# A change to a kernel

A Trainium2 kernel in raw Bass. Each change is traced through the code before it is run; then its result is given, and at the end why.

## The inputs

From the reference program:

~~~python
kernel_name = 'mk_recurrent_d1_jaxref_r8_5989d0'
_drawn_inputs = setup_inputs
def setup_inputs(seed: int=0):
    np.random.seed(seed)
    _w = jnp.asarray
    def _L0_attn_setup():
        import jax, jax.numpy as jnp
        import numpy as np
        import math
        B, S, DM = (1, 256, 512)
        H, HKV, HD = (32, 8, 128)
        EPS = 1e-06
        NEG_INF = -1e+30
        def _alibi_slopes(n_heads: int) -> np.ndarray:
            start = 2 ** (-2 ** (-(math.log2(n_heads) - 3)))
            return np.array([start * start ** i for i in range(n_heads)], dtype=np.float32)
        def _rmsnorm(t, w):
            tf = t.astype(jnp.float32)
            inv = jax.lax.rsqrt(jnp.mean(tf * tf, axis=-1, keepdims=True) + EPS)
            return (tf * inv * w).astype(t.dtype)
        key = jax.random.key(seed)
        ks = jax.random.split(key, 5)
        std = 0.02
        return {'x': jax.random.normal(ks[0], (B, S, DM), dtype=jnp.float32), 'Wq': jax.random.normal(ks[1], (H * HD, DM), dtype=jnp.float32) * std, 'Wk': jax.random.normal(ks[2], (HKV * HD, DM), dtype=jnp.float32) * std, 'Wv': jax.random.normal(ks[3], (HKV * HD, DM), dtype=jnp.float32) * std, 'Wo': jax.random.normal(ks[4], (H * HD, DM), dtype=jnp.float32).T * (std / math.sqrt(2 * 32)), 'q_norm_w': jnp.ones((HD,), dtype=jnp.float32), 'k_norm_w': jnp.ones((HD,), dtype=jnp.float32)}
    _L0_attn_in = _L0_attn_setup()
    def _L0_ffn_setup():
        import jax, jax.numpy as jnp
        import numpy as np
        ALPHA = 32
        R = 16
        SCALING = ALPHA / R
        key = jax.random.key(seed)
        k1, k2, k3, k4 = jax.random.split(key, 4)
        B_, S, D = (4, 256, 512)
        H, r, O = (8, R, 512)
        x = jax.random.normal(k1, (B_, S, D), dtype=jnp.float32)
        A = jax.random.normal(k2, (H, r, D), dtype=jnp.float32) * 0.02
        Bm = jax.random.normal(k3, (H, O, r), dtype=jnp.float32) * 0.02
        Wr = jax.random.normal(k4, (H, D), dtype=jnp.float32) * 0.02
        br = jnp.zeros((H,), dtype=jnp.float32)
        return {'x': x, 'A': A, 'B': Bm, 'Wr': Wr, 'br': br}
    _L0_ffn_in = _L0_ffn_setup()
    _d = {'L0_attn_x': _L0_attn_in['x'], 'L0_attn_Wq': _L0_attn_in['Wq'], 'L0_attn_Wk': _L0_attn_in['Wk'], 'L0_attn_Wv': _L0_attn_in['Wv'], 'L0_attn_Wo': _L0_attn_in['Wo'], 'L0_attn_q_norm_w': _L0_attn_in['q_norm_w'], 'L0_attn_k_norm_w': _L0_attn_in['k_norm_w'], 'L0_ffn_A': _L0_ffn_in['A'], 'L0_ffn_B': _L0_ffn_in['B'], 'L0_ffn_Wr': _L0_ffn_in['Wr'], 'L0_ffn_br': _L0_ffn_in['br']}
    _x0 = _d['L0_attn_x']
    _d['L0_attn_x'] = jax.random.normal(jax.random.fold_in(jax.random.key(seed), 1), (2, 512, 512), dtype=_x0.dtype)
    del _x0
    return _d
def setup_inputs(seed=0):
    import zlib
    import numpy as np
    out = dict(_drawn_inputs(seed))
    spreads = {'L0_attn_q_norm_w': (1.0, 0.6), 'L0_attn_k_norm_w': (1.0, 0.6), 'L0_ffn_br': (0.0, 0.8)}
    factors = {'L0_attn_Wq': 8.0,
     'L0_attn_Wk': 8.0,
     'L0_attn_Wv': 8.0,
     'L0_attn_Wo': 8.0,
     'L0_ffn_A': 8.0,
     'L0_ffn_B': 8.0,
     'L0_ffn_Wr': 8.0}
    for name, (base, spread) in spreads.items():
        noise = np.random.default_rng([zlib.crc32(name.encode()), seed]).standard_normal(out[name].shape)
        drawn = base * np.exp(spread * noise) if base else spread * noise
        out[name] = jnp.asarray(drawn.astype(out[name].dtype))
    for name, factor in factors.items():
        out[name] = (out[name] * factor).astype(out[name].dtype)
    return out
~~~

## The kernel

This version passes the check below. Parts that the changes do not touch are left out, as marked.

~~~python
from contextlib import ExitStack
import numpy as np
import concourse.bass as bass
from concourse import mybir
F32 = mybir.dt.float32
F32R = mybir.dt.float32r
ALU = mybir.AluOpType
ACT = mybir.ActivationFunctionType
AX = mybir.AxisListType
P = 128
BATCH, SEQ, DM = 2, 512, 512
HEADS, GROUPS, HD = 32, 8, 128
HPG = HEADS // GROUPS
QB = SEQ // P
BLOCKS = BATCH * QB
UNITS = GROUPS * BLOCKS
KC = DM // P
# ... lines 18 to 20 left out
QKV = QK + HD
EXPERTS, RANK = 8, 16
LOW = EXPERTS * RANK
AW = 256
FFN_SCALE = 2.0 * EXPERTS
LN_EPS, RMS_EPS = 1e-5, 1e-6
# ... lines 27 to 33 stand in the diff
BY_TURN = QB
EARLY_W = 2
QUAD = 32
QUADS = P // QUAD
C_IDENT = 0
C_DIST = C_IDENT + P
C_SLOPE = C_DIST + SEQ
C_FACTOR = C_SLOPE + HEADS
C_END = C_FACTOR + GROUPS * NORMED
def constants():
# ... lines 44 to 51 left out
    f = np.full((GROUPS, NORMED), math.sqrt(HD))
    f[:, :HPG] = -1.0 / slopes.astype(np.float64).reshape(GROUPS, HPG)
# ... lines 54 to 62 left out
PER_HEAD = counter([HPG] * BLOCKS)
# ... lines 64 to 74 left out
def build(nc, x, wqkv, wo, aw, bt, br, qkw, consts, y):
    with ExitStack() as ctx:
        def sb(name, shape, dt=F32):
# ... lines 78 to 80 left out
        def sem(name):
            return ctx.enter_context(nc.semaphore(name))
# ... lines 83 to 87 left out
        x_sb = sb("x_sb", [BLOCKS, DM])
        xt_hi, xt_lo = (sb(f"xt_{p}", [KC, BLOCKS * P], F32R) for p in ("hi", "lo"))
        w_raw = sb("w_raw", [KC, QKV])
        w_hi, w_lo = (sb(f"w_{p}", [KC, QKV], F32R) for p in ("hi", "lo"))
        wo_raw = sb("wo_raw", [HPG, DM])
        wo_hi, wo_lo = (sb(f"wo_{p}", [HPG, DM], F32R) for p in ("hi", "lo"))
# ... lines 94 to 99 left out
        probs = sb("probs", [HPG, SEQ])
# ... lines 101 to 111 left out
        bt_hi, bt_lo = pt_hi[:, QB - 1, :], pt_lo[:, QB - 1, :]
        o_hi, o_lo = (sb(f"o_{p}", [HPG, P], F32R) for p in ("hi", "lo"))
        acc = sb("acc", [BLOCKS, DM])
        gate = sb("gate", [BLOCKS, DM])
# ... lines 116 to 135 left out
        aw_hi = wo_hi[:, 2:HPG, :].rearrange("p a (b n) -> p (a b) n", b=2)
        aw_lo = wo_lo[:, 2:HPG, :].rearrange("p a (b n) -> p (a b) n", b=2)
        lt_hi = pt_hi[:, 2, :].rearrange("p (a s n) -> p a s n", a=2, s=2)
        lt_lo = pt_lo[:, 2, :].rearrange("p (a s n) -> p a s n", a=2, s=2)
        bt_raw = gate[:, BLOCKS - 1, :]
# ... lines 141 to 147 stand in the diff
        mix_ps = psum("mix_ps", [512])
        mixed_by_head = mix_ps[:, :].rearrange("p (h n) -> p h n", h=HPG)
        mixed_by_quad = mix_ps[:, :].rearrange("p (a h n) -> p h a n", a=QUADS, h=HPG)
        out_ps = psum("out_ps", [512])
        k_ps = qkv_ps[:, 1, 0:HD]
        v_ps = qkv_ps[:, 1, HD:2 * HD]
        x_turn_ps = [turn_ps[:, :], score_ps[:, 2, :]]
        halves = [slice(0, DM // 2), slice(DM // 2, DM)]
        last_mix_ps = [mix_ps[:, 0:2 * P], qkv_ps[:, 0, 0:2 * P]]
        ffn_ps = [mix_ps, out_ps]
        gate_ps = [ffn_ps[b] for b in (0, 1, 0, 1, 0, 1, 1, 0)]
# ... lines 159 to 165 left out
        w_first = [sem(f"w_first{c}") for c in range(KC)]
# ... lines 167 to 183 left out
        ffn_hi_done = sem("ffn_hi_done")
        ffn_lo_done = sem("ffn_lo_done")
        low_done = sem("low_done")
        logits_done = sem("logits_done")
        route_done = sem("route_done")
        route_inv_done = sem("route_inv_done")
        low_scaled = sem("low_scaled")
        low_turned = sem("low_turned")
# ... lines 192 to 198 stand in the diff
        w_hi_done = sem("w_hi_done")
        w_lo_done = sem("w_lo_done")
        w_lo_by_dve = sem("w_lo_by_dve")
        w_lo_by_pool = sem("w_lo_by_pool")
        wo_hi_done = sem("wo_hi_done")
        wo_lo_done = sem("wo_lo_done")
        slope_set = sem("slope_set")
# ... lines 206 to 227 left out
        recip_ready = sem("recip_ready")
        probs_ready = sem("probs_ready")
# ... lines 230 to 248 left out
        def pipeline(eng, slot):
            with eng.Fori(0, GROUPS - 1) as g:
                for t in range(3, BLOCKS + 3):
                    slot(g, t, GROUPS)
            for t in range(3, BY_PE):
                slot(GROUPS - 1, t, 1)
# ... lines 255 to 258 left out
        def by_both(t):
            return t % BLOCKS == W_SLOT - 2
# ... lines 261 to 291 left out
        def _(sp):
            def load_x(t):
                sp.dma_start(x_sb[:, t, :], x[t * P:(t + 1) * P, :]).then_inc(x_loaded[t], 16)
            def load_w(c):
                sp.dma_start(w_raw[:, c, :], wqkv[0:1, :, c * QKV:(c + 1) * QKV].rearrange("a p n -> p (a n)")).then_inc(w_first[c], 16)
            load_x(0)
            load_w(0)
            sp.dma_start(ident, consts[:, C_IDENT:C_DIST]).then_inc(ident_loaded, 16)
            load_x(1)
            for c in range(1, KC):
                load_w(c)
            load_x(2)
            sp.dma_start(aw_raw, aw.rearrange("p (c n) -> p c n", c=KC)).then_inc(ffn_loaded, 16)
            sp.dma_start(cst[:, C_DIST:C_END], consts[:, C_DIST:C_END]).then_inc(small_loaded, 16)
            sp.dma_start(br_sb[:, :], br).then_inc(small_loaded, 16)
            sp.dma_start(qkw_sb[:, :], qkw).then_inc(small_loaded, 16)
            for t in range(3, 6):
                load_x(t)
            sp.dma_start(bt_raw, bt).then_inc(bt_loaded, 16)
            for t in range(6, BLOCKS):
                load_x(t)
            sp.dma_start(wo_raw[:, :, :].rearrange("p c n -> p (c n)"), wo[0:1].rearrange("a p n -> p (a n)")).then_inc(wo_loaded, 16)
            def move(g, t, u):
                i, to = t % QB, moved[t % 2]
                n = (i + 1) * P // 2
                if u is not None:
                    sp.wait_ge(qk_squared_ready, ONE(g, u - BY_TURN, 1))
                    for q in range(QUADS):
                        sp.dma_start(turning_qk[u % 2, q, :, :].rearrange("(k r) n -> r k n", k=QUADS),
                                     qk_squared[q * QUAD:(q + 1) * QUAD, :, :]).then_inc(qk_written, 16)
                for pair in range(2):
                    sp.wait_ge(probs_squared, TWO(g, t, pair + 1))
                    for q in range(QUADS):
                        sp.dma_start(turning[t % 2, q, :, pair * n:(pair + 1) * n].rearrange("(k r) n -> r k n", k=QUADS),
                                     squared[q * QUAD:(q + 1) * QUAD, :, pair, 0:n]).then_inc(probs_written[pair], 16)
                if u is not None:
                    sp.wait_ge(qk_written, QK_WRITTEN(g, u - BY_TURN, 16 * QUADS))
                    sp.dma_start(qk_moved[:, :, :], turning_qk[u % 2, :, :, :].rearrange("q p n -> p q n")).then_inc(qk_moved_ready, 16)
                for pair in range(2):
                    sp.wait_ge(probs_written[pair], WRITTEN(g, t, 16 * QUADS))
                    sp.dma_start(to[:, :, pair, 0:n],
# ... lines 333 to 338 stand in the diff
                sp.wait_ge(wo_lo_done, g * HPG + HPG)
                sp.dma_start(wo_raw[:, 2 * half:2 * half + 2, :].rearrange("p c n -> p (c n)"),
                             wo[bass.ds(g + 1, 1), :, 2 * half * DM:2 * (half + 1) * DM].rearrange("a p n -> p (a n)")).then_inc(wo_loaded, 16)
            def slot(g, t, left):
                if left > 1 and t in (3, 4):
# ... lines 344 to 352 left out
            def load_x_again(blocks):
                if 0 in blocks:
                    sp.wait_ge(kv_ready, ONE(GROUPS - 1, 0, 1))
                if BLOCKS - 1 in blocks:
                    sp.wait_ge(wo_lo_done, GROUPS * HPG)
                for m in blocks:
                    sp.dma_start(x_late[m], x[m * P:(m + 1) * P, :]).then_inc(x_again, 16)
            sp.wait_ge(xt_turned, BLOCKS)
            for t in range(2):
                move(0, t, None)
            slot(0, 2, GROUPS)
            pipeline(sp, slot)
            for t in range(BLOCKS - 2):
                sp.wait_ge(y_ready, t + 1)
                sp.dma_start(y[t * P:(t + 1) * P, :], acc[:, t, :]).then_inc(stored, 16)
            sp.wait_ge(last_y_ready, 1)
            sp.dma_start(y[(BLOCKS - 2) * P:(BLOCKS - 1) * P, :], acc[:, BLOCKS - 2, :]).then_inc(stored, 16)
            for k, cols in enumerate(halves):
                sp.wait_ge(last_y_ready, k + 2)
                sp.dma_start(y[(BLOCKS - 1) * P:BLOCKS * P, cols], acc[:, BLOCKS - 1, cols]).then_inc(stored, 16)
            sp.wait_ge(stored, 16 * (BLOCKS + 1))
        @block.gpsimd
        def _(pool):
# ... lines 376 to 382 left out
            def split_w(group, chunks=range(KC)):
                for c in chunks:
                    pool.wait_ge(w_hi_done, group * KC + (c + 1))
                    nc.gpsimd.tensor_tensor(w_lo[:, c, :], w_raw[:, c, :], w_hi[:, c, :].bitcast(F32),
                                            ALU.subtract).then_inc(w_lo_by_pool, 1)
            def split_first_w(c):
                pool.wait_ge(w_hi_done, c + 1)
                nc.gpsimd.tensor_tensor(w_lo[:, c, :], w_raw[:, c, :], w_hi[:, c, :].bitcast(F32),
                                        ALU.subtract).then_inc(w_lo_done, 1)
            def split_wo(group, heads):
                for h in heads:
                    pool.wait_ge(wo_hi_done, group * HPG + (h + 1))
                    nc.gpsimd.tensor_tensor(wo_lo[:, h, :], wo_raw[:, h, :], wo_hi[:, h, :].bitcast(F32),
                                            ALU.subtract).then_inc(wo_lo_done, 1)
            def inverse_rms(g, u):
# ... lines 398 to 402 left out
                nc.gpsimd.tensor_tensor(inv[:, :], inv_rms[:, :], factor[:, :], ALU.mult).then_inc(inv_ready, 1)
            def turned_lo(g, t):
                for j in range(BY_POOL if by_both(t) else t % QB + 1):
                    pool.wait_ge(pt_hi_ready, PER_KEY_BLOCK(g, t, j + 1))
                    nc.gpsimd.tensor_tensor(by_quad(pt_lo, j), moved_block(t, j), by_quad(pt_hi, j).bitcast(F32),
# ... lines 408 to 419 stand in the diff
                    nc.gpsimd.tensor_tensor(x_late[m], x_late[m], acc[:, m, :], ALU.add).then_inc(rest_ready, 1)
            def slot(g, t, left):
                if t % BLOCKS == W_SLOT:
                    turned_lo(g, t - 2)
                if here(t + 2, left):
                    inverse_rms(g, t + 2)
                if t % BLOCKS == W_SLOT and here(t + 3, left):
                    split_w(g + 1, range(EARLY_W, KC))
# ... lines 428 to 454 left out
            slot(0, 2, GROUPS)
            pipeline(pool, slot)
            end(GROUPS - 1)
        @block.scalar
        def _(act):
            def split_w(group, chunks):
                if 0 in chunks:
                    act.wait_ge(w_loaded, group * 16 * KC)
                for c in chunks:
                    if c < EARLY_W:
                        act.wait_ge(w_left, (group - 1) * EARLY_W + (c + 1))
                    nc.scalar.activation(w_hi[:, c, :], w_raw[:, c, :], ACT.Copy).then_inc(w_hi_done, 1)
            def split_first_w(chunks):
                for c in chunks:
                    act.wait_ge(w_first[c], 16)
                    nc.scalar.activation(w_hi[:, c, :], w_raw[:, c, :], ACT.Copy).then_inc(w_hi_done, 1)
            def split_wo(group, heads):
                act.wait_ge(wo_loaded, group * 32 + 16)
                for h in heads:
                    nc.scalar.activation(wo_hi[:, h, :], wo_raw[:, h, :], ACT.Copy).then_inc(wo_hi_done, 1)
            def turned_x_hi(t):
                act.wait_ge(xt_turned, t + 1)
                nc.scalar.activation(xt_hi[:, :, t * P:(t + 1) * P],
                                     x_turn_ps[t % 2].rearrange("p (c n) -> p c n", c=KC),
                                     ACT.Copy).then_inc(xt_hi_done, 1)
            def route_exp(p):
                act.wait_ge(logits_done, 2 * p + 2)
                for b in range(2):
                    nc.scalar.activation(route[:, b, :], logits[:, b, :], ACT.Exp, bias=logit_max[:, b:b + 1], scale=-1.0,
                                         accum_out=route_sum[:, b:b + 1]).then_inc(route_done, 1)
# ... lines 485 to 500 stand in the diff
                    act.wait_ge(biased_ready, PER_HEAD(g, t, h + 1))
                    nc.scalar.activation(probs[:, h, 0:n], probs[:, h, 0:n], ACT.Exp, bias=neg_max[:, h:h + 1],
                                         scale=-1.0, accum_out=total[:, h:h + 1]).then_inc(exp_ready, 1)
            def normalize_probs(g, t, heads, to=probs):
                n = keys_of(t) * P
                act.wait_ge(recip_ready, TWO(g, t, heads[0] // 2 + 1))
                for h in heads:
                    nc.scalar.activation(to[:, h, 0:n], probs[:, h, 0:n], ACT.Copy,
                                         scale=recip[:, h:h + 1]).then_inc(probs_ready, 1)
            def mixed_hi(g, u, left):
                act.wait_ge(mix_ready, ONE(g, u, 1))
                nc.scalar.activation(o_part(o_hi, u, left), mixed(u, left), ACT.Copy).then_inc(o_hi_ready, 1)
            def last_mixed_hi(g, u, pair):
                act.wait_ge(mix_ready, ONE(g, u, pair + 1))
                nc.scalar.activation(o_hi[:, 2 * pair:2 * pair + 2, :], last_mix_ps[pair].rearrange("p (h n) -> p h n", h=2),
                                     ACT.Copy).then_inc(o_hi_ready, 1)
            def turned_qk_hi(g, u):
# ... lines 518 to 524 left out
                nc.scalar.activation((q_hi[:, :] if ui > 0 else q_full).rearrange("p (h a n) -> p h a n", h=HPG, a=QUADS),
                                     q_turned, ACT.Copy).then_inc(qk_hi_ready, 1)
                if u < BY_TURN:
                    act.wait_ge(qk_turned, TWO(g, u, 2))
                if ui == 0:
                    nc.scalar.activation(k_full[:, :].rearrange("p (a n) -> p a n", a=QUADS), k_turned, ACT.Copy,
                                         scale=both_w[:, :]).then_inc(k_full_ready, 1)
                nc.scalar.activation(ks, k_turned, ACT.Copy, scale=both_w[:, :]).then_inc(qk_hi_ready, 1)
            def square_qk(g, u):
# ... lines 534 to 536 left out
                elif u > BY_TURN:
# ... lines 538 to 542 left out
            def value_hi(g, u):
                nc.scalar.activation(v_hi[:, u // QB % BATCH, u % QB, :], v_ps, ACT.Copy).then_inc(v_hi_ready, 1)
            def moved_hi(g, t):
# ... lines 546 to 548 left out
                for j in range(t % QB + 1):
                    nc.scalar.activation(by_quad(pt_hi, j), moved_block(t, j), ACT.Copy).then_inc(pt_hi_ready, 1)
            def turned_hi(t, n):
                act.wait_ge(probs_turned, last_turns(t) + n + 1)
                if n == 0:
                    act.wait_ge(mix_ready, ONE(GROUPS - 1, t, 0))
                nc.scalar.activation(pt_hi[:, n, :], turn_bank(n), ACT.Copy).then_inc(pt_hi_ready, 1)
            def slot(g, t, left):
                w_due = t % BLOCKS == W_SLOT and here(t + 3, left)
# ... lines 558 to 561 left out
                if t % BLOCKS == W_SLOT:
                    moved_hi(g, t - 2)
                if w_due:
                    split_w(g + 1, range(0, EARLY_W + 1))
                if here(t, left):
                    exponentials(g, t, range(0, HPG))
                if w_due:
# ... lines 569 to 576 stand in the diff
                    act.wait_ge(out_ready, ONE(g, t - 2, 0))
                    split_wo(g + t // BLOCKS, range(0, 2))
                if here(t, left):
                    normalize_probs(g, t, range(2, HPG))
                if wo_due:
                    split_wo(g + t // BLOCKS, range(2, HPG))
# ... lines 583 to 586 left out
            def end(g):
                before, last = BLOCKS - 2, BLOCKS - 1
                exponentials(g, before, range(0, HPG))
                mixed_hi(g, before - 2, 1)
                turned_qk_hi(g, last)
                for pair in range(2):
                    act.wait_ge(probs_written[pair], WRITTEN(g, before, 0))
# ... lines 594 to 600 stand in the diff
                    turned_hi(before, n)
                exponentials(g, last, range(3, HPG))
                normalize_probs(g, last, range(0, 2))
                normalize_probs(g, last, range(2, HPG))
                mixed_hi(g, before, 1)
# ... lines 606 to 611 left out
            split_first_w(range(1, KC))
            turned_x_hi(1)
            act.wait_ge(ffn_loaded, 16)
            act.wait_ge(aw_zeroed, 3)
            nc.scalar.activation(aw_hi[:, :, 0:LOW + EXPERTS], aw_raw[:, :, :], ACT.Copy).then_inc(ffn_hi_done, 1)
# ... lines 617 to 623 stand in the diff
            square_qk(0, 1)
            value_hi(0, 1)
            turned_low_hi(0)
            act.wait_ge(both_w_set, 1)
            turned_qk_hi(0, 0)
            turned_x_hi(4)
# ... lines 630 to 636 stand in the diff
            normalize_probs(0, 0, range(2, HPG))
            turned_low_hi(1)
# ... lines 639 to 649 stand in the diff
            exponentials(0, 1, range(2, HPG))
            normalize_probs(0, 1, range(0, 2))
            turned_qk_hi(0, 2)
            normalize_probs(0, 1, range(2, HPG))
            turned_low_hi(2)
# ... lines 655 to 665 stand in the diff
            end(GROUPS - 1)
        @block.vector
        def _(dve):
            nc.vector.memset(aw_hi[:, 0, :].bitcast(F32), 0.0).then_inc(aw_zeroed, 1)
            nc.vector.memset(aw_hi[:, 1:KC, :].bitcast(F32), 0.0).then_inc(aw_zeroed, 1)
            nc.vector.memset(aw_lo.bitcast(F32), 0.0).then_inc(aw_zeroed, 1)
            for _ in range(LINE_FILL):
                dve.sem_inc(filled, 1)
            def moments_of(t):
# ... lines 675 to 679 left out
                nc.vector.tensor_scalar(var_eps[:, t:t + 1], moments[:, t, 1:2], LN_EPS, None, ALU.add).then_inc(var_done, 1)
            def normalize_x(t):
                dve.wait_ge(rstd_done, t + 1)
                nc.vector.tensor_scalar(x_sb[:, t, :], x_sb[:, t, :], moments[:, t, 0:1], rstd[:, t:t + 1],
                                        ALU.subtract, ALU.mult).then_inc(xn_done, 1)
            def split_first_w(c):
                dve.wait_ge(w_hi_done, c + 1)
                dve.wait_ge(w_lo_done, c)
                nc.vector.tensor_tensor(w_lo[:, c, :], w_raw[:, c, :], w_hi[:, c, :].bitcast(F32),
                                        ALU.subtract).then_inc(w_lo_done, 1)
            def turned_x_lo(t):
                dve.wait_ge(xt_hi_done, t + 1)
                nc.vector.tensor_tensor(xt_lo[:, :, t * P:(t + 1) * P],
                                        x_turn_ps[t % 2].rearrange("p (c n) -> p c n", c=KC),
                                        xt_hi[:, :, t * P:(t + 1) * P].bitcast(F32), ALU.subtract).then_inc(xt_lo_done, 1)
            def router_logits(p):
                dve.wait_ge(low_done, p + 1)
                for b in range(2):
                    nc.vector.tensor_tensor_reduce(logits[:, b, :], low_ps[p % 2][:, b, LOW:LOW + EXPERTS], br_sb[:, :],
                                                   -1.0, HUGE, ALU.add, ALU.min, logit_max[:, b:b + 1]).then_inc(logits_done, 1)
            def scale_low(p):
# ... lines 701 to 703 left out
                for b in range(2):
                    nc.vector.scalar_tensor_tensor(
# ... lines 706 to 708 left out
                        op0=ALU.mult, op1=ALU.mult).then_inc(low_scaled, 1)
            def turned_low_lo(p):
                dve.wait_ge(lt_hi_done, p + 1)
                nc.vector.tensor_tensor(lt_lo[:, p % 2, :, :], lt_ps[p], lt_hi[:, p % 2, :, :].bitcast(F32),
                                        ALU.subtract).then_inc(lt_lo_done, 1)
            def set_slope(g, t):
                if t > 0:
                    dve.wait_ge(biased_ready, PER_HEAD(g, t, 0))
# ... lines 717 to 723 left out
                nc.vector.tensor_copy(factor[:, :], cst[:, bass.ds(col + C_FACTOR, NORMED)]).then_inc(factor_set, 1)
            def bias(g, t, h, at_end=False):
                n = keys_of(t) * P
                by_twos = t > 2 and not at_end and (h >= 2 or has_half(t))
                if not (by_twos and h % 2 == 1):
                    dve.wait_ge(scores_ready, PER_HEAD(g, t, h + (2 if by_twos else 1)))
                    if t > 0 and h % 2 == 0 and not at_end:
                        dve.wait_ge(probs_squared, TWO(g, t - 1, h // 2 + 1))
                    dve.sem_inc(scores_taken, 1)
                nc.vector.tensor_tensor_reduce(
                    probs[:, h, 0:n], score_bank(t, h), cst[:, C_DIST + SEQ - n:C_DIST + SEQ],
                    slope[:, h:h + 1], HUGE, ALU.add, ALU.min, neg_max[:, h:h + 1]).then_inc(biased_ready, 1)
            def reciprocals(g, t, h):
                dve.wait_ge(exp_ready, PER_HEAD(g, t, h + 2))
                nc.vector.reciprocal(recip[:, h:h + 2], total[:, h:h + 2]).then_inc(recip_ready, 1)
            def square_probs(g, t, h):
                n = keys_of(t) * P
                dve.wait_ge(probs_ready, PER_HEAD(g, t, h + 2))
# ... lines 742 to 747 left out
                blocks = squared[:, :, h // 2, :].rearrange("p k (j h n) -> p h j k n", j=QB, h=HPG // 2)
                nc.vector.transpose(blocks[:, :, 0:keys_of(t), :, :],
                                    probs[:, h:h + 2, 0:n].rearrange("p h (j k n) -> p h j k n", k=QUADS, n=QUAD)).then_inc(probs_squared, 1)
            def turned_qk_lo(g, u):
# ... lines 752 to 754 left out
                if ui > 0:
                    dve.wait_ge(qk_hi_ready, TWO(g, u, 1))
                    by_quad_of_head = "p (h a n) -> p h a n"
                    nc.vector.tensor_tensor(q_lo[:, :].rearrange(by_quad_of_head, h=HPG, a=QUADS), q_turned,
                                            q_hi[:, :].bitcast(F32).rearrange(by_quad_of_head, h=HPG, a=QUADS),
                                            ALU.subtract).then_inc(qk_lo_ready, 1)
                dve.wait_ge(qk_hi_ready, TWO(g, u, 2))
                nc.vector.scalar_tensor_tensor(out=k_lo[:, b, ks].rearrange("p (a n) -> p a n", a=QUADS), in0=k_turned,
                                               scalar=both_w[:, :],
                                               in1=k_hi[:, b, ks].bitcast(F32).rearrange("p (a n) -> p a n", a=QUADS),
                                               op0=ALU.mult, op1=ALU.subtract).then_inc(qk_lo_ready, 1)
            def mixed_lo(g, u, left):
                dve.wait_ge(o_hi_ready, ONE(g, u, 1))
                nc.vector.tensor_tensor(o_part(o_lo, u, left), mixed(u, left), o_part(o_hi, u, left).bitcast(F32),
                                        ALU.subtract).then_inc(o_lo_ready, 1)
            def last_mixed_lo(g, u, pair):
                dve.wait_ge(o_hi_ready, ONE(g, u, pair + 1))
                nc.vector.tensor_tensor(o_lo[:, 2 * pair:2 * pair + 2, :], last_mix_ps[pair].rearrange("p (h n) -> p h n", h=2),
                                        o_hi[:, 2 * pair:2 * pair + 2, :].bitcast(F32), ALU.subtract).then_inc(o_lo_ready, 1)
            def square_sums(g, u):
# ... lines 775 to 777 left out
                nc.vector.tensor_reduce(sums[:, :], squares[:, :, :], AX.X, ALU.add).then_inc(sums_ready, 1)
            def value_lo(g, u):
                b, ui = u // QB % BATCH, u % QB
                dve.wait_ge(v_hi_ready, ONE(g, u, 1))
                nc.vector.tensor_tensor(v_lo[:, b, ui, :], v_ps, v_hi[:, b, ui, :].bitcast(F32), ALU.subtract).then_inc(v_lo_ready, 1)
            def normalize_k(g, u):
                dve.wait_ge(inv_ready, ONE(g, u, 1))
                nc.vector.tensor_tensor(qk_norm[:, HPG, :], k_ps, inv[:, HPG:NORMED].broadcast_to([P, HD]),
                                        ALU.mult).then_inc(k_norm_ready, 1)
            def normalize_q(g, u):
                nc.vector.tensor_tensor(qk_norm[:, 0:HPG, :], q_ps(u).rearrange("p (h d) -> p h d", h=HPG),
                                        inv[:, 0:HPG].unsqueeze(2).broadcast_to([P, HPG, HD]), ALU.mult).then_inc(q_norm_ready, 1)
# ... lines 790 to 795 left out
            def split_w(group, chunks):
                for c in chunks:
                    dve.wait_ge(w_hi_done, group * KC + (c + 1))
                    nc.vector.tensor_tensor(w_lo[:, c, :], w_raw[:, c, :], w_hi[:, c, :].bitcast(F32),
                                            ALU.subtract).then_inc(w_lo_by_dve, 1)
            def moved_lo(g, t):
                for j in range(BY_POOL, t % QB + 1):
                    dve.wait_ge(pt_hi_ready, PER_KEY_BLOCK(g, t, j + 1))
                    nc.vector.tensor_tensor(by_quad(pt_lo, j), moved_block(t, j), by_quad(pt_hi, j).bitcast(F32),
                                            ALU.subtract).then_inc(moved_lo_by_dve, 1)
            def turned_lo(t, n):
# ... lines 807 to 817 stand in the diff
                nc.vector.tensor_tensor(acc[:, m, :], out_ps[:, :], acc[:, m, :], ALU.add).then_inc(acc_ready, 1)
            def last_y(m, k, share, cols):
                dve.wait_ge(rest_ready, m - (BLOCKS - 2) + 1)
                dve.wait_ge(out_ready, ONE(GROUPS - 1, BLOCKS - 2, k + 1))
                nc.vector.tensor_tensor(acc[:, m, cols], share, gate[:, m, cols], ALU.mult).then_inc(share_gated, 1)
                dve.wait_ge(share_gated, k + 1)
                nc.vector.tensor_tensor(acc[:, m, cols], acc[:, m, cols], x_late[m][:, cols], ALU.add).then_inc(last_y_ready, 1)
# ... lines 825 to 847 left out
            def slot(g, t, left):
                if t % BLOCKS == W_SLOT:
# ... lines 850 to 857 left out
                    bias(g, t, 2)
                    bias(g, t, 3)
                if (t + 1) % BLOCKS == 0 and here(t + 1, left):
                    set_slope(g, t + 1)
                if here(t + 2, left):
# ... lines 863 to 870 stand in the diff
                    reciprocals(g, t, 2)
                if here(t + 2, left):
                    normalize_q(g, t + 2)
                    square_both(g, t + 2)
                if here(t - 3, left):
                    add_out(g, t - 3)
                if here(t, left):
                    square_probs(g, t, 0)
                if here(t + 1, left):
                    turned_qk_lo(g, t + 1)
                if here(t, left):
# ... lines 882 to 889 stand in the diff
                    bias(g, before, h)
                reciprocals(g, before, 0)
                reciprocals(g, before, 2)
# ... lines 893 to 899 stand in the diff
                mixed_lo(g, before - 1, 1)
                bias(g, last, 3, at_end=True)
                reciprocals(g, last, 0)
                for n in range(keys_of(before)):
                    turned_lo(before, n)
# ... lines 905 to 909 left out
                last_y(before, 0, out_ps[:, :], slice(0, DM))
                for pair in range(2):
                    last_mixed_lo(g, last, pair)
                for k, cols in enumerate(halves):
                    last_y(last, k + 1, score_ps[:, k, 0:DM // 2], cols)
# ... lines 915 to 923 left out
            dve.wait_ge(ffn_hi_done, 1)
            nc.vector.tensor_tensor(aw_lo[:, :, 0:LOW + EXPERTS], aw_raw[:, :, :], aw_hi[:, :, 0:LOW + EXPERTS].bitcast(F32),
                                    ALU.subtract).then_inc(ffn_lo_done, 1)
# ... lines 927 to 931 left out
            nc.vector.tensor_tensor(both_w[:, :], qkw_sb[:, 0:1], qkw_sb[:, 1:2], ALU.mult).then_inc(both_w_set, 1)
            set_factor(0, 0)
            set_slope(0, 0)
            normalize_k(0, 0)
            normalize_q(0, 0)
# ... lines 937 to 943 stand in the diff
            moments_of(4)
            turned_x_lo(3)
            moments_of(5)
            square_sums(0, 1)
            turned_low_lo(0)
# ... lines 949 to 952 left out
            turned_qk_lo(0, 0)
            normalize_k(0, 1)
            normalize_q(0, 1)
            bias(0, 0, 0)
            bias(0, 0, 1)
# ... lines 958 to 963 stand in the diff
            moments_of(6)
            reciprocals(0, 0, 0)
            moments_of(7)
            turned_qk_lo(0, 1)
            reciprocals(0, 0, 2)
            turned_low_lo(1)
            normalize_x(6)
            normalize_x(7)
# ... lines 972 to 980 stand in the diff
            bias(0, 1, 0)
            bias(0, 1, 1)
            scale_low(2)
            router_logits(3)
            bias(0, 1, 2)
            bias(0, 1, 3)
            reciprocals(0, 1, 0)
            scale_low(3)
            turned_qk_lo(0, 2)
            reciprocals(0, 1, 2)
            turned_low_lo(2)
# ... lines 992 to 997 stand in the diff
            normalize_q(0, 3)
            dve.wait_ge(acc_ready, 1)
            slot(0, 2, GROUPS)
            pipeline(dve, slot)
            end(GROUPS - 1)
        @block.tensor
        def _(pe):
# ... lines 1005 to 1008 left out
            def project_q(g, t, c):
                m = t % BLOCKS
                rows = slice(m * P, (m + 1) * P)
                if c == 0:
                    if two_banks(t):
                        pe.wait_ge(q_norm_ready, ONE(g, t - 2, 1))
                    elif t > 0:
# ... lines 1016 to 1018 left out
                if t == 0:
                    pe.wait_ge(w_lo_done, c + 1)
                elif m == 0 and c < EARLY_W:
                    pe.wait_ge(w_lo_by_dve, (g + t // BLOCKS - 1) * EARLY_W + (c + 1))
                elif m == 0:
                    pe.wait_ge(w_lo_by_pool, (g + t // BLOCKS - 1) * (KC - EARLY_W) + (c - EARLY_W + 1))
                last = three(q_ps(t), xt_hi[:, c, rows], xt_lo[:, c, rows], w_hi[:, c, 0:QW], w_lo[:, c, 0:QW], c == 0, c == KC - 1)
                if c == KC - 1:
                    last.then_inc(q_ready, 1)
            def project_kv(g, t, c):
# ... lines 1029 to 1033 left out
                last = three(qkv_ps[:, 1, 0:QKV - QW], xt_hi[:, c, rows], xt_lo[:, c, rows],
                             w_hi[:, c, QW:QKV], w_lo[:, c, QW:QKV], c == 0, c == KC - 1)
                if m == BLOCKS - 1 and c < EARLY_W:
                    last.then_inc(w_left, 1)
                if c == KC - 1:
                    last.then_inc(kv_ready, 1)
            def project(g, t, chunks=range(KC)):
# ... lines 1041 to 1045 left out
                elif two_banks(t):
# ... lines 1047 to 1050 left out
                    for c in range(EARLY_W, KC):
# ... lines 1052 to 1057 left out
            def turn_x(t):
# ... lines 1059 to 1061 left out
                elif t == 5:
                    pe.wait_ge(qk_lo_ready, 1)
                elif t >= 6:
                    pe.wait_ge(qk_lo_ready, t - 4)
                elif t >= 2:
                    pe.wait_ge(xt_lo_done, t - 1)
                for c in range(KC):
                    tr = pe.transpose(x_turn_ps[t % 2][:, c * P:(c + 1) * P], x_sb[:, t, c * P:(c + 1) * P], ident)
                tr.then_inc(xt_turned, 1)
            def low_ranks(p):
# ... lines 1072 to 1078 stand in the diff
                    for c in range(KC):
                        last = three(low_ps[p % 2][:, b, :], xt_hi[:, c, rows], xt_lo[:, c, rows],
                                     aw_hi[:, c, :], aw_lo[:, c, :], c == 0, c == KC - 1)
                last.then_inc(low_done, 1)
            def turn_low(p):
                pe.wait_ge(low_scaled, 2 * p + 2)
                if p == 1:
                    pe.wait_ge(biased_ready, PER_HEAD(0, 0, 3))
                elif p >= 2:
                    pe.wait_ge(biased_ready, PER_HEAD(0, 1, p + 1))
                for b in range(2):
                    tr = pe.transpose(lt_ps[p][:, b, :], low[:, p % 2, b, :], ident)
                tr.then_inc(low_turned, 1)
            def gate_in(t):
                if t == 0:
# ... lines 1094 to 1104 stand in the diff
            def scores(g, t, h):
                n, hs, b = keys_of(t) * P, slice(h * HD, (h + 1) * HD), t // QB % BATCH
                if h == 0:
                    pe.wait_ge(qk_lo_ready, K_AND_Q_LO(g, t + 1, 0))
                    if t % QB == 0:
                        pe.wait_ge(k_full_ready, PER_BATCH(g, t, 1))
                if t < 2:
                    if t > 0 or h >= 2:
                        pe.wait_ge(biased_ready, PER_HEAD(g, t, h - 1))
                    if h == 0:
                        pe.wait_ge(lt_lo_done, t + 1)
                elif h == 0:
                    pe.wait_ge(biased_ready, PER_HEAD(g, t, 0))
                elif h == 3 and not has_half(t):
                    pe.wait_ge(biased_ready, PER_HEAD(g, t, 1))
# ... lines 1120 to 1129 left out
                else:
                    pe.wait_ge(qk_lo_ready, K_AND_Q_LO(g, u, 0))
                for h in range(HPG):
                    tr = pe.transpose(turn_ps[:, h * P:(h + 1) * P], qk_norm[:, h, :], ident)
                tr.then_inc(qk_turned, 1)
# ... lines 1135 to 1141 stand in the diff
                source = probs if t == BLOCKS - 1 else late_probs
                if n == 0:
                    pe.wait_ge(probs_ready, PER_HEAD(GROUPS - 1, t, HPG))
                if t == BY_PE and n == 1:
                    pe.wait_ge(v_lo_ready, ONE(GROUPS - 1, BLOCKS - 1, 1))
                if t == BY_PE and n == 2:
                    pe.wait_ge(qk_lo_ready, K_AND_Q_LO(GROUPS - 1, BLOCKS, 0))
# ... lines 1149 to 1151 left out
            def mix(g, u, left):
# ... lines 1153 to 1156 left out
                for j in range(i + 1):
                    if by_pe(u, left):
                        pe.wait_ge(pt_lo_by_dve, last_turns(u) + j + 1)
                    elif by_both(u) and j >= BY_POOL:
# ... lines 1161 to 1165 left out
            def out(g, u):
                pe.wait_ge(o_lo_ready, ONE(g, u, 1))
                pe.wait_ge(acc_ready, 1 + ONE(g, u - 1, 1))
                for h in range(HPG):
                    if u % BLOCKS == 0:
                        pe.wait_ge(wo_lo_done, (g + u // BLOCKS) * HPG + (h + 1))
# ... lines 1172 to 1184 left out
            def last_out(g, u):
                pe.wait_ge(biased_ready, PER_HEAD(g, u, HPG))
                for pair in range(2):
                    pe.wait_ge(o_lo_ready, ONE(g, u, pair + 1))
                    for k, cols in enumerate(halves):
                        for h in (2 * pair, 2 * pair + 1):
                            last = three(score_ps[:, k, 0:DM // 2], o_hi[:, h, :], o_lo[:, h, :],
# ... lines 1192 to 1234 left out
            project(0, 0, range(2, KC))
# ... lines 1236 to 1239 left out
            project(0, 1, range(2, KC))
# ... lines 1241 to 1255 left out
            project(0, 2, range(2, KC))
# ... lines 1257 to 1271 left out
            project(0, 3, range(2, KC))
# ... lines 1273 to 1280 left out
            slot(0, 2, GROUPS)
            pipeline(pe, slot)
            end(GROUPS - 1)
def kernel(L0_attn_x, L0_attn_Wq, L0_attn_Wk, L0_attn_Wv, L0_attn_Wo, L0_attn_q_norm_w, L0_attn_k_norm_w,
# ... lines 1285 to 1287 left out
    def by_group(w, heads):
        return np.asarray(w).reshape(GROUPS, heads * HD, KC, P).transpose(0, 3, 2, 1)
    wqkv = np.concatenate([by_group(L0_attn_Wq, HPG), by_group(L0_attn_Wk, 1), by_group(L0_attn_Wv, 1)], axis=3)
    wo = np.asarray(L0_attn_Wo).reshape(DM, GROUPS, HPG, HD).transpose(1, 3, 2, 0)
    aw = np.concatenate([np.asarray(L0_ffn_A).reshape(LOW, DM), np.asarray(L0_ffn_Wr)], axis=0)
    aw = aw.reshape(LOW + EXPERTS, KC, P).transpose(2, 1, 0)
    arrays = {
        "x": np.asarray(L0_attn_x).reshape(BLOCKS * P, DM),
        "wqkv": wqkv.reshape(GROUPS, P, KC * QKV),
        "wo": wo.reshape(GROUPS, P, HPG * DM),
        "aw": aw.reshape(P, KC * (LOW + EXPERTS)),
        "bt": np.asarray(L0_ffn_B).transpose(0, 2, 1).reshape(LOW, DM),
# ... lines 1300 to 1306 left out
    y = nc.dram_tensor("y", (BLOCKS * P, DM), F32, kind="ExternalOutput").ap()
    build(nc, *args, y)
    r = run_bass_kernel_spmd(nc, [arrays], core_ids=[0])
    return r.results[0]["y"].reshape(BATCH, SEQ, DM)
~~~

## The check

Each version is built for the chip and then run in the instruction-level simulator with its race detector on. The run must end, and the outputs must be finite and agree with the reference within bounds. A version can fail by a data race, a semaphore race, a deadlock, NaN or inf, wrong values, a read of memory that it has not written, or a refusal by the build. The simulator fills memory that was never written with NaN and refuses most reads of bytes that still belong to an earlier tile.

## Change 1, to the kernel above

~~~diff
--- before.py
+++ after.py
@@ -27,7 +27,7 @@
 MASKED = 1e30
 HUGE = 3e38
 WARMING = 21
-LINE_FILL = 19
+LINE_FILL = 8
 BY_PE = BLOCKS - 2
 W_SLOT = 5
 BY_POOL = 2
@@ -141,7 +141,7 @@
         late_probs = squared[:, :, :, :].rearrange("p k s n -> p k (s n)")
         x_late = [w_raw[:, :, :].rearrange("p c n -> p (c n)")[:, m * DM:(m + 1) * DM] for m in range(BLOCKS - 2)]
         x_late += [wo_raw[:, m, :] for m in range(2)]
-        gate_tanh = [wo_raw[:, 2 + m % 2, :] for m in range(BLOCKS)]
+        gate_tanh = [w_raw[:, m, 0:DM] for m in range(2)]
         qkv_ps = psum("qkv_ps", [2, 512])
         score_ps = psum("score_ps", [3, 512])
         turn_ps = psum("turn_ps", [512])
@@ -192,7 +192,6 @@
         lt_hi_done = sem("lt_hi_done")
         lt_lo_done = sem("lt_lo_done")
         gate_in_done = sem("gate_in_done")
-        gate_in_kept = sem("gate_in_kept")
         gate_tanh_done = sem("gate_tanh_done")
         gate_done = sem("gate_done")
         w_left = sem("w_left")
@@ -333,6 +332,7 @@
                                  turning[t % 2, :, :, pair * n:(pair + 1) * n].rearrange("q p n -> p q n")).then_inc(probs_moved, 16)
             def next_w(g, chunks):
                 sp.wait_ge(kv_ready, ONE(g, 0, 1))
+                sp.wait_ge(gate_done, BLOCKS)
                 for c in chunks:
                     sp.dma_start(w_raw[:, c, :], wqkv[bass.ds(g + 1, 1), :, c * QKV:(c + 1) * QKV].rearrange("a p n -> p (a n)")).then_inc(w_loaded, 16)
             def next_wo(g, half):
@@ -408,12 +408,10 @@
                                             ALU.subtract).then_inc(pt_lo_by_pool, 1)
             def finish_y(m):
                 pool.wait_ge(acc_ready, 1 + ONE(GROUPS - 1, m, 1))
-                pool.wait_ge(gate_done, m + 1)
                 nc.gpsimd.tensor_tensor(acc[:, m, :], acc[:, m, :], gate[:, m, :], ALU.mult).then_inc(gated_ready, 1)
                 pool.wait_ge(gated_ready, m + 1)
                 nc.gpsimd.tensor_tensor(acc[:, m, :], acc[:, m, :], x_late[m], ALU.add).then_inc(y_ready, 1)
             def start_last_y():
-                pool.wait_ge(gate_done, BLOCKS)
                 for k, m in enumerate((BLOCKS - 2, BLOCKS - 1)):
                     nc.gpsimd.tensor_tensor(acc[:, m, :], acc[:, m, :], gate[:, m, :], ALU.mult).then_inc(rest_gated, 1)
                     pool.wait_ge(rest_gated, k + 1)
@@ -485,16 +483,13 @@
             def turned_low_hi(p):
                 act.wait_ge(low_turned, p + 1)
                 nc.scalar.activation(lt_hi[:, p % 2, :, :], lt_ps[p], ACT.Copy).then_inc(lt_hi_done, 1)
-            def keep_gate_in(t):
+            def gate_tangent(t):
                 act.wait_ge(gate_in_done, t + 1)
-                nc.scalar.activation(gate[:, t, :], gate_ps[t][:, :], ACT.Copy, scale=FFN_SCALE / 2).then_inc(gate_in_kept, 1)
-            def gate_tangents(blocks):
-                for m in blocks:
-                    if m == 0:
-                        act.wait_ge(wo_lo_done, GROUPS * HPG)
-                    elif m >= 2:
-                        act.wait_ge(gate_done, m - 1)
-                    nc.scalar.activation(gate_tanh[m], gate[:, m, :], ACT.Tanh).then_inc(gate_tanh_done, 1)
+                if t == 0:
+                    act.wait_ge(w_lo_done, KC)
+                elif t >= 2:
+                    act.wait_ge(gate_done, t - 1)
+                nc.scalar.activation(gate_tanh[t % 2], gate_ps[t][:, :], ACT.Tanh).then_inc(gate_tanh_done, 1)
             def exponentials(g, t, heads):
                 n = keys_of(t) * P
                 for h in heads:
@@ -569,8 +564,6 @@
                     split_w(g + 1, range(EARLY_W + 1, KC))
                 if here(t, left):
                     normalize_probs(g, t, range(0, 2))
-                if left == 1 and t < W_SLOT:
-                    gate_tangents(range(2 * (t - 3), 2 * (t - 3) + 2))
                 if here(t + 1, left):
                     turned_qk_hi(g, t + 1)
                 if wo_due:
@@ -594,7 +587,6 @@
                 normalize_probs(g, before, range(0, 2), late_probs)
                 normalize_probs(g, before, range(2, HPG), late_probs)
                 moved_hi(g, before - 1)
-                gate_tangents(range(4, BLOCKS))
                 exponentials(g, last, range(0, 3))
                 mixed_hi(g, before - 1, 1)
                 for n in range(keys_of(before)):
@@ -617,7 +609,7 @@
             square_qk(0, 0)
             value_hi(0, 0)
             act.wait_ge(bt_loaded, 16)
-            nc.scalar.activation(bt_hi, bt_raw, ACT.Copy).then_inc(ffn_hi_done, 1)
+            nc.scalar.activation(bt_hi, bt_raw, ACT.Copy, scale=FFN_SCALE / 2).then_inc(ffn_hi_done, 1)
             route_exp(0)
             turned_x_hi(2)
             turned_x_hi(3)
@@ -630,7 +622,7 @@
             turned_x_hi(5)
             route_exp(1)
             exponentials(0, 0, range(0, 2))
-            keep_gate_in(0)
+            gate_tangent(0)
             exponentials(0, 0, range(2, HPG))
             normalize_probs(0, 0, range(0, 2))
             turned_qk_hi(0, 1)
@@ -639,11 +631,11 @@
             split_wo(0, range(0, 2))
             square_qk(0, 2)
             value_hi(0, 2)
-            keep_gate_in(1)
+            gate_tangent(1)
             turned_x_hi(6)
             turned_x_hi(7)
-            keep_gate_in(2)
-            keep_gate_in(3)
+            gate_tangent(2)
+            gate_tangent(3)
             route_exp(2)
             exponentials(0, 1, range(0, 2))
             route_exp(3)
@@ -655,11 +647,11 @@
             split_wo(0, range(2, HPG))
             square_qk(0, 3)
             value_hi(0, 3)
-            keep_gate_in(4)
+            gate_tangent(4)
             turned_low_hi(3)
-            keep_gate_in(5)
-            keep_gate_in(6)
-            keep_gate_in(7)
+            gate_tangent(5)
+            gate_tangent(6)
+            gate_tangent(7)
             moved_hi(0, 0)
             slot(0, 2, GROUPS)
             pipeline(act, slot)
@@ -807,11 +799,10 @@
                 dve.wait_ge(pt_hi_ready, PER_KEY_BLOCK(GROUPS - 1, t, n + 1))
                 nc.vector.tensor_tensor(pt_lo[:, n, :], turn_bank(n), pt_hi[:, n, :].bitcast(F32),
                                         ALU.subtract).then_inc(pt_lo_by_dve, 1)
-            def multiply_gate(blocks):
-                for m in blocks:
-                    dve.wait_ge(gate_tanh_done, m + 1)
-                    nc.vector.scalar_tensor_tensor(out=gate[:, m, :], in0=gate_tanh[m], scalar=1.0,
-                                                   in1=gate[:, m, :], op0=ALU.add, op1=ALU.mult).then_inc(gate_done, 1)
+            def multiply_gate(t):
+                dve.wait_ge(gate_tanh_done, t + 1)
+                nc.vector.scalar_tensor_tensor(out=gate[:, t, :], in0=gate_tanh[t % 2], scalar=1.0,
+                                               in1=gate_ps[t][:, :], op0=ALU.add, op1=ALU.mult).then_inc(gate_done, 1)
             def add_out(g, u):
                 m = u % BLOCKS
                 dve.wait_ge(out_ready, ONE(g, u, 1))
@@ -863,8 +854,6 @@
                     value_lo(g, t + 2)
                 if here(t, left):
                     reciprocals(g, t, 0)
-                if left == 1 and t == 4:
-                    multiply_gate(range(0, 2))
                 if here(t + 2, left):
                     normalize_k(g, t + 2)
                 if here(t, left):
@@ -882,8 +871,6 @@
                     square_probs(g, t, 2)
                 if here(t - 2, left):
                     mixed_lo(g, t - 2, left)
-                if left == 1 and t == 4:
-                    multiply_gate(range(2, 4))
             def end(g):
                 before, last = BLOCKS - 2, BLOCKS - 1
                 for h in range(HPG):
@@ -893,7 +880,6 @@
                 add_out(g, before - 3)
                 mixed_lo(g, before - 2, 1)
                 turned_qk_lo(g, last)
-                multiply_gate(range(4, BLOCKS))
                 add_out(g, before - 2)
                 for h in range(3):
                     bias(g, last, h, at_end=True)
@@ -937,7 +923,8 @@
             moments_of(3)
             router_logits(0)
             dve.wait_ge(ffn_hi_done, 2)
-            nc.vector.tensor_tensor(bt_lo, bt_raw, bt_hi.bitcast(F32), ALU.subtract).then_inc(ffn_lo_done, 1)
+            nc.vector.scalar_tensor_tensor(out=bt_lo, in0=bt_raw, scalar=FFN_SCALE / 2, in1=bt_hi.bitcast(F32),
+                                           op0=ALU.mult, op1=ALU.subtract).then_inc(ffn_lo_done, 1)
             normalize_x(3)
             scale_low(0)
             turned_x_lo(2)
@@ -958,6 +945,7 @@
             router_logits(1)
             turned_x_lo(4)
             turned_x_lo(5)
+            multiply_gate(0)
             bias(0, 0, 2)
             bias(0, 0, 3)
             scale_low(1)
@@ -972,9 +960,12 @@
             square_probs(0, 0, 0)
             square_sums(0, 2)
             value_lo(0, 2)
+            multiply_gate(1)
             turned_x_lo(6)
             normalize_k(0, 2)
             normalize_q(0, 2)
+            multiply_gate(2)
+            multiply_gate(3)
             turned_x_lo(7)
             router_logits(2)
             square_probs(0, 0, 2)
@@ -992,6 +983,8 @@
             turned_low_lo(3)
             square_sums(0, 3)
             value_lo(0, 3)
+            for t in range(4, BLOCKS):
+                multiply_gate(t)
             square_probs(0, 1, 0)
             square_probs(0, 1, 2)
             normalize_k(0, 3)
@@ -1072,7 +1065,7 @@
                 if p == 0:
                     pe.wait_ge(ffn_lo_done, 1)
                 if p >= 2:
-                    pe.wait_ge(gate_in_kept, p + 1)
+                    pe.wait_ge(gate_done, p + 1)
                 pe.wait_ge(xt_lo_done, 2 * p + 2)
                 for b in range(2):
                     rows = slice((2 * p + b) * P, (2 * p + b + 1) * P)
@@ -1094,11 +1087,11 @@
                     pe.wait_ge(ffn_lo_done, 2)
                 pe.wait_ge(lt_lo_done, t // 2 + 1)
                 if t in (2, 3):
-                    pe.wait_ge(gate_in_kept, t - 1)
+                    pe.wait_ge(gate_done, t - 1)
                 elif t == 6:
-                    pe.wait_ge(gate_in_kept, 6)
+                    pe.wait_ge(gate_done, 6)
                 elif t == 7:
-                    pe.wait_ge(gate_in_kept, 5)
+                    pe.wait_ge(gate_done, 5)
                 a = t // 2 % 2
                 three(gate_ps[t][:, :], lt_hi[:, a, t % 2, :], lt_lo[:, a, t % 2, :], bt_hi, bt_lo,
                       True, True).then_inc(gate_in_done, 1)
@@ -1135,7 +1128,7 @@
             def turn_k(g, u):
                 pe.wait_ge(k_norm_ready, ONE(g, u, 1))
                 if u == 3:
-                    pe.wait_ge(gate_in_kept, BLOCKS)
+                    pe.wait_ge(gate_done, BLOCKS)
                 out = (score_ps[:, 2, 0:P] if u < 3 else out_ps[:, 0:P])
                 pe.transpose(out, qk_norm[:, HPG, :], ident).then_inc(qk_turned, 1)
             def turn_probs(t, n):
~~~

### Trace

1. Hunks, in order.
 - `LINE_FILL` 19 to 8: the count of `dve.sem_inc(filled, 1)`.
 - `gate_tanh` moves from `wo_raw[:, 2 + m % 2, :]` to `w_raw[:, m, 0:DM]`, two buffers.
 - `gate_in_kept` is removed.
 - `next_w` gains `sp.wait_ge(gate_done, BLOCKS)`.
 - `finish_y` and `start_last_y` lose their `gate_done` waits.
 - `keep_gate_in` and `gate_tangents` become `gate_tangent(t)`: Tanh straight from PSUM `gate_ps[t]`.
 - The late calls in the Activation slot and end go away; `bt_hi` gains scale `FFN_SCALE / 2`; prologue calls are renamed in place.
 - `multiply_gate(t)` reads PSUM, writes `gate[:, t, :]`, and moves into the Vector prologue.
 - `bt_lo` becomes a scaled subtraction.
 - PE waits on `gate_in_kept` in `low_ranks`, `gate_in` and `turn_k` become waits on `gate_done` with the same counts.

2. Arithmetic. `FFN_SCALE / 2` is 8. The old code kept h = 8·ps and formed (tanh(h) + 1)·h. The new `bt_hi` is 8·bt rounded to F32R, and `bt_lo` is `bt_raw*8 - bt_hi`. The product in PSUM is therefore already h, and `(tanh + 1.0) * gate_ps` is the same value. Eight is a power of two, so rounding is unchanged. The scale is applied once in each part. Values agree.

3. Legality. `gate_tanh[t % 2]` is [128, 512] F32 in SBUF, and QKV is 768 wide (3072 columns over four chunks, equal to the six `x_late` blocks), so 0:512 fits. `multiply_gate` has one SBUF and one PSUM tensor input; the Trainium skill's PSUM page allows VectorE at most one tensor input from PSUM. Tanh reads PSUM on ScalarE. No space grows.

4. Who still reads `w_raw` chunks 0 and 1 when Tanh 0 writes? Readers are the `w_hi` copies on the same Activation queue and the `w_lo` subtractions, each incrementing `w_lo_done` once per chunk. `act.wait_ge(w_lo_done, KC)` is 4, all of them. Tanh 1 follows on the same queue. Tanh 2 waits `gate_done` 1, Tanh 3 waits 2, Tanh 7 waits 6, which is the multiply of t-2 that read the same buffer. Closed.

5. The next writer of `w_raw` is the DMA in `next_w`, which waits `gate_done` 8, the last read of either buffer. `load_x_again` comes in the last group, after those DMAs in SP order. The old use of `wo_raw` chunks 2 and 3 disappears, so the removed `wo_lo_done` wait has nothing left to guard there.

6. `bt_raw` is `gate[:, 7, :]`. `multiply_gate(7)` overwrites it. Its readers are the Activation copy, covered by `dve.wait_ge(ffn_hi_done, 2)`, and the Vector subtraction, covered through the waits on `ffn_lo_done` 2 in `gate_in(0)`, on `gate_in_done` and on `gate_tanh_done`. The load DMA is covered through `bt_loaded`. Closed.

7. PSUM banks. `gate_ps` order is mix, out, mix, out, mix, out, out, mix. `gate_in(2)` waits `gate_done` 1 (block 0, mix); `gate_in(3)` waits 2 (block 1, out). `low_ranks(2)` waits 3 and `low_ranks(3)` waits 4. `gate_in(6)` waits 6 (block 5, out); `gate_in(7)` waits 5 (block 4, mix). `gate_in(5)` relies on `lt_lo_done` 3, whose producer `turned_low_lo(2)` follows `scale_low(3)` and `router_logits(3)` on the Vector queue. The last reader is now the multiply, and each Tanh precedes its multiply through `gate_tanh_done`. No overlap among these.

8. After block 7, who guards `mix_ps` against `mix(0, 0)`? Formerly `moved_hi(0, 0)` came after `keep_gate_in(7)` on Activation, which ordered the first `mix`. Now the last reader is Vector's `multiply_gate(7)`, and `moved_hi(0, 0)` proves only Tanh 7. `turn_k(0, 3)` waits `gate_done` 8. It also needs `k_norm_ready` for block 3, and `normalize_k(0, 3)` stands after the multiplies. Vector does `turned_qk_lo(g, t + 1)`, block 3 at slot 2, before `mixed_lo(g, t - 2)`, which suggests the turn comes before the mix on PE. Likewise `scores(0, 2, 3)` can wait on a bias issued after the multiplies. The PE slot itself is left out; its order is not printed.

9. Deadlock, block 0. Vector stops at `multiply_gate(0)` after `turned_x_lo(5)`. Activation reaches `gate_tangent(0)` after `route_exp(1)` (needs `router_logits(1)`, earlier) and exponentials of heads 0 and 1 (biases 0 and 1, earlier). `gate_in(0)` needs `ffn_lo_done` 2 and `lt_lo_done` 1, both earlier. `turn_low(1)` needs `low_scaled` 4 and biased 3, both later on Vector, so `gate_in(0)` must precede it on PE; those prologue lines are left out.

10. Blocks 1 to 3. Before `multiply_gate(1)` Vector has done `value_lo(0, 2)`; Activation has done `value_hi(0, 2)` and then Tanh 1. Before blocks 2 and 3 Activation needs `turned_x_hi(7)`. `turn_x(7)` needs `qk_lo_ready` 3, given by `turned_qk_lo` of blocks 0 (1) and 1 (2 more). `gate_in(2)` and `(3)` need `gate_done` 1 and 2, already given. Tanh 2 and 3 precede `route_exp(2)`, so they need nothing from the later `router_logits(2)`. `scores(0, 1, 2)` needs a later bias, so again only an odd PE order could block.

11. Blocks 4 to 7. Vector has passed `turned_low_lo(3)`, whose input `turned_low_hi(3)` stands before Tanh 5. Tanh 4 and 5 need `gate_done` 3 and 4, already given. Then multiply 4 frees Tanh 6, multiply 5 frees `gate_in(6)` and Tanh 7, and `gate_in(7)` needs 5. The chain ends at 8. Vector then runs `square_probs` and `normalize_k(0, 3)`, and PE's wait on 8 in `turn_k` comes after that. SP's new wait depends on nothing SP must issue later.

12. Removed pool waits. `finish_y(0)` waits `acc_ready` of the last group, incremented by Vector `add_out` long after the prologue multiplies. The Trainium skill describes VectorE's queue as strict FIFO. `start_last_y` reads gate 6 and 7 with no printed wait, yet pool has consumed later Vector signals such as `pt_hi_ready` chains, `w_hi_done` and the ones fed by `squared` data. That list needs correcting: `w_hi_done` and `pt_hi_ready` are Activation's, but they follow SP transfers gated on `gate_done` 8 or on Vector's `probs_squared`; that orders the multiplies all the same.

13. `LINE_FILL` only changes a count; a wait on `filled` is not printed, and nothing printed rests on 19.

14. Forecast: counts, values and buffer lifetimes all hold. The riskiest new access is the Vector read of `gate_ps[7]` against the first `mix`; the line that should close it is `pe.wait_ge(gate_done, BLOCKS)` in `turn_k`. The remaining doubt is PE's unprinted order, for that race and for a prologue deadlock. A pass is expected.

Verdict before the run: it passes the check (chance of passing: 80 in 100).

### Result

The version failed with a data race.

~~~text
RaceCondition: Single-core race (core 0)
WRITE(probs) without proper synchronization with prior op READ(probs) which is Activation instruction #1143, but this WRITE is only synchronized with Activation instructions through #1142.
Prior Instruction I-1518 : ACT Activation wait:S[recip_ready]>=125 out=[dt.float32@squared_set:[[2048, 128], [1, 384]]] in=[dt.float32@probs_set:[[2048, 128], [1, 384]], 0, dt.float32@recip_set:[[4, 128], [1, 1]], 0] func=ActivationFunctionType.Copy  update:S[probs_ready]++1
Current Instruction I-2532 : DVE TENSOR_TENSOR_REDUCE_ADD_MIN out=[dt.float32@probs_set:[[2048, 128], [1, 512]], dt.float32@neg_max_set:[[4, 128], [1, 1]]] in=[dt.float32@score_ps_set:[[1536, 128], [1, 512]], dt.float32@cst_set+128:[[712, 128], [1, 512]], 300000000000000000000000000000000000000, dt.float32@slope_set:[[4, 128], [1, 1]]] isa_opcode=174 verify=True op_name=TENSOR_TENSOR_REDUCE_ADD_MIN rd1_en=True subdim=0 shape=CustomDveShape.TTSS imm2=0.0 row=1 perf_max=0 stateful=False 
~~~

## Trying a fix

The read is head 0 of `normalize_probs(g, before, range(0, 2), late_probs)`: 384 columns is block 6, and `recip_ready` 125 is 2*(7*8+6)+1. The write is `bias(g, last, h, at_end=True)` for block 7, 512 columns. With `at_end`, `bias` skips its `probs_squared` wait, and Vector is synchronized only through Activation #1142, one before that read. Formerly `multiply_gate(range(4, BLOCKS))` stood in Vector's `end`; its `gate_tanh_done` waits named Tanhs issued after both `normalize_probs` calls. Removing that call also removed this ordering. A repair must order all four block 6 copies before the block 7 biases. One `probs_ready` wait ahead of the first bias covers heads 0 to 3, including the later head 3 bias, and the `recip` overwrite; a wait inside `bias` would touch every block.

~~~diff
--- before.py
+++ after.py
@@ -882,4 +882,5 @@
                 turned_qk_lo(g, last)
                 add_out(g, before - 2)
+                dve.wait_ge(probs_ready, PER_HEAD(g, before, HPG))
                 for h in range(3):
                     bias(g, last, h, at_end=True)
~~~

The count is the one `turn_probs` already uses for block 6, so Vector passes only after every copy has read `probs`. Those copies need `reciprocals(g, before, 0)` and `reciprocals(g, before, 2)`, both earlier on Vector. The removed Tanh wait demanded later Activation work, so a new cycle is unlikely. The remaining risk is another ordering that the removed gate waits supplied, in lines left out; `start_last_y` appears covered by earlier `sums_ready` waits. A pass is expected. Chance of passing: 87 in 100.

The patched version passed the check.

The patch cures the fault, and the run confirms it in the simulator; the patched version was not run on a chip. The move of the gate work stays. Head 0's bias also waits for the copies of heads 1 to 3, which a wait per head would not ask; before the change it stood behind the Tanhs that follow all four copies. "a wait inside `bias` would touch every block" holds only for a wait without a condition: one under `at_end` would touch block 7 alone. The forecast's `sums_ready` cover for `start_last_y` rests on left-out lines.

## Why change 1 failed

A write on one engine needs a wait, direct or through a chain of waits, that shows another engine's earlier read of the same bytes complete. The rule comes from the message; the Trainium skill's architecture page also calls unsynchronised access to the same memory a real hazard. Before the change the Tanh waits in Vector's `end` supplied it, although they named another buffer. A chip could therefore overwrite block 6 exponentials not yet normalised (not run).

The trace in hindsight. Step 12 was too narrow: its conclusion about the pool's reads of `gate` stands, but it treated "Removed pool waits" as the removed protection and asked only about readers of `gate`. The waits inside the deleted late Vector calls were never listed. Step 1 noted that "The late calls in the Activation slot and end go away" and that `multiply_gate` "moves into the Vector prologue", but no later step returned to `end`.

The diff and the printed `end` show where the deleted calls stood, and `not at_end` is printed in `bias`; that was enough to see the lost edge. Whether the tensor engine's order in its `end` supplied another edge cannot be read from the printed lines; the message shows that none did.

Step 14 therefore erred in saying that "buffer lifetimes all hold", and its choice of `gate_ps[7]` against the first `mix` as the riskiest access missed the place. Neither that race nor the prologue deadlock was reported in the failing run, and the patched version passes with the same gate lines. Steps 4, 5 and 7, on the Tanh buffers and the PSUM banks, hold.

To carry over. When work that waits on another engine is moved or removed, check which later accesses on the waiting engine relied on that wait to follow the other engine's earlier accesses to the same bytes, as the write after a read did here, including buffers the moved work never touched.
